# A change to a kernel

A Trainium2 kernel in Tile for eight cores. Each change is traced through the code before it is run; then its result is given, and at the end why.

## The inputs

From the reference program:

~~~python
kernel_name = 'mk_metaformer_d1_conv_nchw256_r4_a75ec5'
_drawn_inputs = setup_float32
def setup_float32(seed: int=0):
    np.random.seed(seed)
    _w = jnp.asarray
    def _rec_inputs():
        import jax
        import jax.numpy as jnp
        _gk = jax.random.key(0)
        x = 7.22e-05 + 1 * jax.random.normal(jax.random.fold_in(_gk, 1), (8, 64, 16, 16), jnp.float32)
        return x
    x = _rec_inputs()
    def _L0_conv_setup():
        import jax, jax.numpy as jnp
        import numpy as np
        key = jax.random.key(0)
        ks = jax.random.split(key, 7)
        B, C, H, W = (8, 64, 16, 16)
        Ck, Cv, Co = (32, 32, 64)
        s = lambda fan_in: 1.0 / np.sqrt(fan_in)
        return {'x': jax.random.normal(ks[0], (B, C, H, W), dtype=jnp.float32), 'w_kq': jax.random.normal(ks[1], (Ck, C), dtype=jnp.float32) * s(C), 'b_kq': jax.random.normal(ks[2], (Ck,), dtype=jnp.float32) * s(C), 'w_v': jax.random.normal(ks[3], (Cv, C), dtype=jnp.float32) * s(C), 'b_v': jax.random.normal(ks[4], (Cv,), dtype=jnp.float32) * s(C), 'w_o': jax.random.normal(ks[5], (Co, Cv), dtype=jnp.float32) * s(Cv), 'b_o': jax.random.normal(ks[6], (Co,), dtype=jnp.float32) * s(Cv)}
    _L0_conv_all = _L0_conv_setup()
    _L0_conv_in = {k: v for k, v in _L0_conv_all.items() if k in ('w_kq', 'b_kq', 'w_v', 'b_v', 'w_o', 'b_o')}
    del _L0_conv_all
    def _L0_ffn_setup():
        import jax, jax.numpy as jnp
        import numpy as np
        N_EXPERTS = 8
        TOP_K = 2
        key = jax.random.key(0)
        ks = jax.random.split(key, 5)
        B, T, C, E, H = (8, 512, 64, 8, 682)
        scale = 1.0 / np.sqrt(C)
        return {'x': jax.random.normal(ks[0], (B, T, C), dtype=jnp.float32), 'router_w': jax.random.normal(ks[1], (E, C), dtype=jnp.float32) * scale, 'w1': jax.random.normal(ks[2], (E, H, C), dtype=jnp.float32) * scale, 'w2': jax.random.normal(ks[3], (E, C, H), dtype=jnp.float32) * (1.0 / np.sqrt(H)), 'w3': jax.random.normal(ks[4], (E, H, C), dtype=jnp.float32) * scale}
    _L0_ffn_all = _L0_ffn_setup()
    _L0_ffn_in = {k: v for k, v in _L0_ffn_all.items() if k in ('router_w', 'w1', 'w2', 'w3')}
    del _L0_ffn_all
    return {'x': x, 'L0_conv_w_kq': _L0_conv_in['w_kq'], 'L0_conv_b_kq': _L0_conv_in['b_kq'], 'L0_conv_w_v': _L0_conv_in['w_v'], 'L0_conv_b_v': _L0_conv_in['b_v'], 'L0_conv_w_o': _L0_conv_in['w_o'], 'L0_conv_b_o': _L0_conv_in['b_o'], 'L0_ffn_router_w': _L0_ffn_in['router_w'], 'L0_ffn_w1': _L0_ffn_in['w1'], 'L0_ffn_w2': _L0_ffn_in['w2'], 'L0_ffn_w3': _L0_ffn_in['w3']}
def setup_float32(seed=0):
    import zlib
    import numpy as np
    out = dict(_drawn_inputs(seed))
    spreads = {}
    factors = {'L0_conv_b_kq': 4.796}
    for name, (base, spread) in spreads.items():
        noise = np.random.default_rng([zlib.crc32(name.encode()), seed]).standard_normal(out[name].shape)
        drawn = base * np.exp(spread * noise) if base else spread * noise
        out[name] = jnp.asarray(drawn.astype(out[name].dtype))
    for name, factor in factors.items():
        out[name] = (out[name] * factor).astype(out[name].dtype)
    return out
def setup_inputs():
    return {k: jnp.asarray(v).astype(jnp.bfloat16) for k, v in setup_float32(0).items()}
~~~

## The kernel

This version passes the check below.

~~~python
from concourse import mybir
F32 = mybir.dt.float32
BF = mybir.dt.bfloat16
ACT = mybir.ActivationFunctionType
OP = mybir.AluOpType
AX = mybir.AxisListType
ENG = mybir.EngineType
NE = 8
NM = 5
MAIN = 640
REM = 42
BASE0 = 0
CORES = ("core_a", "core_b", "hbm")
def input_shard_spec():
    return {
        "x": (CORES, None, None, None),
        "L0_ffn_w1": (CORES, None, None),
        "L0_ffn_w2": (CORES, None, None),
        "L0_ffn_w3": (CORES, None, None),
    }
def kernel(tc, ins, outs):
    nc = tc.nc
    ins = {k: v[tuple(slice(None) for _ in v.shape)] for k, v in ins.items()}
    out = outs[0][:, :, :, :]
    with tc.sbuf_pool(name="sb", bufs=1) as sb:
        wall = [
            sb.tile([128, NE, 384], BF, name="w13a"),
            sb.tile([128, NE, 320], BF, name="w13b"),
            sb.tile([128, NE, 384], BF, name="w2all"),
        ]
        every = sb.tile([64, NE, 256], BF, name="every")
        with tc.collective(
            replica_groups=[list(range(8))], shared_outs=[w[:] for w in wall] + [every[:]], sems=4
        ) as cc:
            with tc.manual_schedule(engines={ENG.PE, ENG.Activation, ENG.DVE, ENG.SP, ENG.Pool}):
                _body(tc, nc, sb, ins, out, cc, wall, every)
CAP = 128
def _body(tc, nc, sb, ins, out, cc, wall, every):
    x = ins["x"].rearrange("b c h w -> (b c) (h w)")
    w1, w3, w2 = (ins["L0_ffn_" + k].rearrange("e r c -> (e r) c") for k in ("w1", "w3", "w2"))
    def bcast(k, dst, src):
        inc = cc.remote_dma_broadcast_einops(dst[:], src, remote_sem=cc.sems[k], repeat="R p f -> S p R f")
        cc.wait_inc(cc.sems[k], inc, acquire=[dst[:]])
    def T(shape, dtype, name):
        return sb.tile(shape, dtype, name=name)
    xs = T([64, 256], BF, "xs")
    wkq = T([32, 64], BF, "wkq")
    wv = T([32, 64], BF, "wv")
    wo = T([64, 32], BF, "wo")
    bkq = T([32, 1], BF, "bkq")
    bv = T([32, 1], BF, "bv")
    bo = T([1, 64], BF, "bo")
    rw = T([8, 64], BF, "rw")
    w13n = [T([128, NM * 64], BF, f"wn{s}") for s in range(2)]
    w13r = [T([64, 64], BF, f"wr{s}") for s in range(2)]
    n2 = T([64, 704], BF, "n2")
    ones2 = T([128, 256], BF, "ones2")
    nc.vector.memset(ones2[:], 1.0)
    for s in range(2):
        nc.vector.memset(w13r[s][:], 0.0)
    nc.vector.memset(n2[:, 682:704], 0.0)
    nc.sync.dma_start(out=xs[:], in_=x)
    nc.scalar.dma_start(out=wkq[:], in_=ins["L0_conv_w_kq"])
    for s, w in enumerate((w1, w3)):
        nc.sync.dma_start(out=w13n[s][:], in_=w[0:MAIN].rearrange("(p m) c -> p (m c)", p=128))
    for s, w in enumerate((w1, w3)):
        nc.sync.dma_start(out=w13r[s][0:REM, :], in_=w[MAIN:682])
    nc.sync.dma_start(out=n2[:, 0:682], in_=w2)
    nc.sync.dma_start(out=rw[:], in_=ins["L0_ffn_router_w"])
    nc.sync.dma_start(out=bo[:], in_=ins["L0_conv_b_o"].unsqueeze(0))
    ident = T([128, 128], BF, "ident")
    nc.gpsimd.affine_select(
        out=ident[:], in_=ones2[:, 0:128], pattern=[[-1, 128]], compare_op=OP.is_equal, fill=0.0, base=0, channel_multiplier=1
    )
    nc.gpsimd.dma_start(out=bkq[:], in_=ins["L0_conv_b_kq"].unsqueeze(1))
    nc.gpsimd.dma_start(out=wo[:], in_=ins["L0_conv_w_o"])
    nc.gpsimd.dma_start(out=wv[:], in_=ins["L0_conv_w_v"])
    nc.gpsimd.dma_start(out=bv[:], in_=ins["L0_conv_b_v"].unsqueeze(1))
    tri = T([128, 128], BF, "tri")
    nc.gpsimd.affine_select(
        out=tri[:], in_=ones2[:, 0:128], pattern=[[1, 128]], compare_op=OP.is_ge, fill=0.0, base=0, channel_multiplier=-1
    )
    slot = T([128, 2 * CAP], BF, "slot")
    nc.gpsimd.iota(slot[:], pattern=[[1, 2 * CAP]], base=1, channel_multiplier=0, allow_small_or_imprecise_dtypes=True)
    w2r = T([128, NE, 64], BF, "w2r")
    nc.gpsimd.memset(w2r[:], 0.0)
    nc.scalar.preload_act_table_set("natural_log_exp_and_others")
    mean64 = T([64, 32], BF, "mean64")
    nc.vector.memset(mean64[:], 1.0 / 64)
    eps6 = T([128, 1], F32, "eps6")
    nc.vector.memset(eps6[:], 1e-6)
    eps5 = T([128, 1], F32, "eps5")
    nc.vector.memset(eps5[:], 1e-5)
    ones = T([1, 128], BF, "ones")
    nc.vector.memset(ones[:], 1.0)
    cen = T([64, 128], BF, "cen")
    for h in range(2):
        nc.vector.tensor_scalar(cen[:, 64 * h : 64 * h + 64], ident[0:64, 0:64], -1.0 / 64, None, op0=OP.add)
    wloc = [T([128, 384], BF, "l0"), T([128, 320], BF, "l1"), T([128, 384], BF, "l2")]
    with tc.psum_pool(name="ps1", bufs=1) as ps1:
        def pa(shape, dtype=F32):
            return ps1.tile(shape, dtype, name="pa", tag="a", bufs=7)
        p_warm = ps1.tile([128, 256], F32, name="p_warm", tag="w", bufs=1)
        def warm(n):
            for _ in range(n):
                nc.tensor.matmul(p_warm[:], lhsT=ident[:], rhs=ones2[:])
        p_xc = pa([64, 256])
        nc.tensor.matmul(p_xc[:], lhsT=cen[:, 0:64], rhs=xs[:])
        p_xc2 = pa([64, 256])
        nc.tensor.matmul(p_xc2[:], lhsT=cen[:, 0:64], rhs=xs[:])
        sq = T([64, 256], BF, "sq")
        nc.scalar.activation(sq[:], p_xc[:], ACT.Square)
        xc = T([64, 256], BF, "xc")
        nc.vector.tensor_copy(xc[:], p_xc2[:])
        p_w = pa([64, 32], BF)
        nc.tensor.transpose(p_w[:, 0:32], wkq[:], ident[0:32, 0:32])
        wkqT = T([64, 32], BF, "wkqT")
        nc.vector.tensor_copy(wkqT[:], p_w[:, 0:32])
        p_var = pa([32, 256])
        nc.tensor.matmul(p_var[:], lhsT=mean64[:], rhs=sq[:])
        p_kq = pa([32, 256])
        nc.tensor.matmul(p_kq[:], lhsT=wkqT[:], rhs=xc[:])
        p_vT = pa([128, 2])
        for i in range(2):
            nc.tensor.matmul(p_vT[:, i : i + 1], lhsT=sq[:, 128 * i : 128 * i + 128], rhs=mean64[:, 0:1])
        lr = T([32, 256], F32, "lr")
        nc.scalar.activation(lr[:], p_var[:], ACT.Ln, bias=eps6[0:32, :])
        r = T([32, 256], F32, "r")
        nc.scalar.activation(r[:], lr[:], ACT.Exp, scale=-0.5)
        lrT = T([128, 2], F32, "lrT")
        nc.scalar.activation(lrT[:], p_vT[:], ACT.Ln, bias=eps6[:])
        rT = T([128, 2], F32, "rT")
        nc.scalar.activation(rT[:], lrT[:], ACT.Exp, scale=-0.5)
        bkq32 = T([32, 1], F32, "bkq32")
        nc.vector.tensor_copy(bkq32[:], bkq[:])
        p_w13 = pa([128, 704], BF)
        for s in range(2):
            o = slice(64 * s, 64 * s + 64)
            for m in range(NM):
                nc.tensor.transpose(p_w13[o, 128 * m : 128 * m + 128], w13n[s][:, 64 * m : 64 * m + 64], ident[:])
        nc.scalar.copy(wloc[0][:], p_w13[:, 0:384])
        bcast(0, wall[0], wloc[0][:])
        p_sm = pa([128, 256], BF)
        nc.tensor.transpose(p_sm[0:32, 0:64], wo[:], ident[0:64, 0:64])
        for i in range(2):
            nc.tensor.transpose(p_sm[:, 128 + 64 * i : 192 + 64 * i], xs[:, 128 * i : 128 * i + 128], ident[0:64, 0:64])
        woT = T([32, 64], BF, "woT")
        nc.scalar.copy(woT[:], p_sm[0:32, 0:64])
        t0 = T([32, 256], BF, "t0")
        nc.vector.tensor_tensor(t0[:], p_kq[:], r[:], op=OP.mult)
        tb = T([32, 256], BF, "tb")
        nc.vector.tensor_scalar(tb[:], t0[:], bkq32[:], None, op0=OP.add)
        p_s = [pa([128, 256]) for _ in range(2)]
        for i in range(2):
            nc.tensor.matmul(p_s[i][:], lhsT=tb[:, 128 * i : 128 * i + 128], rhs=t0[:])
        p_v = pa([128, 136])
        nc.tensor.matmul(p_v[0:64, 0:64], lhsT=wv[:], rhs=woT[:])
        wvoT = T([64, 64], BF, "wvoT")
        nc.scalar.copy(wvoT[:], p_v[0:64, 0:64])
        nc.tensor.transpose(p_sm[0:64, 64:72], rw[:], ident[0:8, 0:8])
        bvb = T([32, 128], BF, "bvb")
        nc.vector.tensor_copy(bvb[:], bv[:].to_broadcast([32, 128]))
        nmx = T([128, 2], F32, "nmx")
        for i in range(2):
            nc.vector.tensor_reduce(nmx[:, i : i + 1], p_s[i][:], axis=AX.X, op=OP.max, negate=True)
        zz = T([128, 2], F32, "zz")
        rz = T([128, 2], F32, "rz")
        et = T([128, 2, 256], BF, "et")
        eT = T([128, 2, 256], BF, "eT")
        for i in range(2):
            nc.scalar.activation(
                et[:, i, :], p_s[i][:], ACT.Exp, bias=nmx[:, i : i + 1], accum_out=zz[:, i : i + 1]
            )
        rw0 = T([64, 8], BF, "rw0")
        nc.vector.tensor_copy(rw0[:], p_sm[0:64, 64:72])
        for s in range(2):
            o = slice(64 * s, 64 * s + 64)
            nc.tensor.transpose(p_w13[o, 640:704], w13r[s][:], ident[0:64, 0:64])
        nc.scalar.copy(wloc[1][:], p_w13[:, 384:704])
        bcast(1, wall[1], wloc[1][:])
        p_vv = pa([128, 2, 64])
        for i in range(2):
            nc.tensor.matmul(p_vv[:, i, :], lhsT=xc[:, 128 * i : 128 * i + 128], rhs=wvoT[:])
        nc.tensor.matmul(p_v[:, 64:128], lhsT=bvb[:], rhs=woT[:], start=True, stop=False)
        nc.tensor.matmul(p_v[:, 64:128], lhsT=ones[:], rhs=bo[:], start=False, stop=True)
        nc.tensor.matmul(p_v[:, 128:136], lhsT=cen[:], rhs=rw0[:])
        vT = T([128, 2, 64], BF, "vT")
        for i in range(2):
            nc.vector.tensor_scalar(vT[:, i, :], p_vv[:, i, :], rT[:, i : i + 1], None, op0=OP.mult)
        t32 = T([128, 2, 64], F32, "t32")
        p_eT = []
        for i in range(2):
            p = pa([128, 2, 128], BF)
            p_eT.append(p)
            for j in range(2):
                nc.tensor.transpose(p[:, j, :], et[:, i, 128 * j : 128 * j + 128], ident[:])
            nc.vector.tensor_copy(eT[:, i, :], p[:].rearrange("p a b -> p (a b)"))
            nc.vector.reciprocal(rz[:, i : i + 1], zz[:, i : i + 1])
        rwT = T([128, 2, 8], BF, "rwT")
        nc.vector.tensor_copy(rwT[:, 0, :], p_v[:, 128:136])
        bb = T([128, 64], F32, "bb")
        nc.vector.tensor_copy(bb[:], p_v[:, 64:128])
        xTb = T([128, 2, 64], F32, "xTb")
        nc.vector.tensor_tensor(
            xTb[:],
            p_sm[:, 128:256].rearrange("p (a c) -> p a c", a=2),
            bb[:].unsqueeze(1).to_broadcast([128, 2, 64]),
            op=OP.add,
        )
        nc.vector.tensor_tensor(rwT[:, 1, :], p_v[:, 128:136], rwT[:, 0, :], op=OP.subtract)
        p_o = []
        for i in range(2):
            p = pa([128, 64])
            p_o.append(p)
            for j in range(2):
                nc.tensor.matmul(
                    p[:], lhsT=eT[:, i, 128 * j : 128 * j + 128], rhs=vT[:, j, :], start=(j == 0), stop=(j == 1)
                )
        for i in range(2):
            nc.vector.scalar_tensor_tensor(
                t32[:, i, :], p_o[i][:], rz[:, i : i + 1], xTb[:, i, :], op0=OP.mult, op1=OP.add
            )
        p_w2 = pa([128, 384], BF)
        for m in range(NM):
            nc.tensor.transpose(p_w2[:, 64 * m : 64 * m + 64], n2[:, m:MAIN:NM], ident[0:64, 0:64])
        for h in range(2):
            nc.tensor.transpose(p_w2[64 * h : 64 * h + 64, 320:384], n2[:, MAIN:704], ident[0:64, 0:64])
        warm(2)
        td = T([128, 2, 2, 64], BF, "td")
        nc.scalar.copy(td[:, :, 0, :], t32[:])
        st = T([128, 2, 6], F32, "st")
        mv = T([128, 2, 2], F32, "mv")
        for i in range(2):
            nc.vector.bn_stats(st[:, i, :], t32[:, i, :])
        nc.vector.tensor_tensor(td[:, :, 1, :], t32[:], td[:, :, 0, :], op=OP.subtract)
        for i in range(2):
            nc.vector.bn_aggr(mv[:, i, :], st[:, i, :])
        p_t = pa([128, 2, 128], BF)
        for i in range(2):
            nc.tensor.transpose(p_t[:, i, :], td[:, i, :, :], ident[:])
        warm(2)
        lr2 = T([128, 2], F32, "lr2")
        nc.scalar.activation(lr2[:], mv[:, :, 1], ACT.Ln, bias=eps5[:])
        rs = T([128, 2], F32, "rs")
        nc.scalar.activation(rs[:], lr2[:], ACT.Exp, scale=-0.5)
        nc.scalar.copy(wloc[2][:], p_w2[:])
        bcast(2, wall[2], wloc[2][:])
        nc.scalar.preload_act_table_set("silu_and_others")
        hlT = T([128, 256], BF, "hlT")
        nc.vector.tensor_copy(hlT[:], p_t[:].rearrange("p a b -> p (a b)"))
        p_l = pa([128, 2, 8])
        for i in range(2):
            for j in range(2):
                nc.tensor.matmul(
                    p_l[:, i, :], lhsT=hlT[:, 128 * i : 128 * i + 128], rhs=rwT[:, j, :], start=(j == 0), stop=(j == 1)
                )
        warm(4)
        tn = T([128, 2, 2, 64], BF, "tn")
        for i in range(2):
            nc.vector.tensor_scalar(
                tn[:, i],
                t32[:, i, :].unsqueeze(1).to_broadcast([128, 2, 64]),
                mv[:, i, 0:1],
                rs[:, i : i + 1],
                op0=OP.subtract,
                op1=OP.mult,
            )
        top = T([128, 2, 8], F32, "top")
        for i in range(2):
            nc.vector.max(top[:, i, :], p_l[:, i, :])
        msk = T([128, 2, 8], BF, "msk")
        nc.vector.tensor_tensor(msk[:], p_l[:], top[:, :, 1:2].to_broadcast([128, 2, 8]), op=OP.is_ge)
        p_c = pa([128, 2, 8])
        nc.tensor.matmul(p_c[:, 0, :], lhsT=tri[:], rhs=msk[:, 0, :])
        nc.tensor.matmul(p_c[:, 1, :], lhsT=tri[:], rhs=msk[:, 1, :], start=True, stop=False)
        nc.tensor.matmul(p_c[:, 1, :], lhsT=ones2[:, 0:128], rhs=msk[:, 0, :], start=False, stop=True)
        p_n = pa([1, 8])
        for i in range(2):
            nc.tensor.matmul(p_n[:], lhsT=ones2[:, 0:1], rhs=msk[:, i, :], start=(i == 0), stop=(i == 1))
        warm(4)
        d = T([128, 2, 8], F32, "d")
        for i in range(2):
            nc.vector.tensor_scalar(
                d[:, i, :], p_l[:, i, :], top[:, i, 0:1], rs[:, i : i + 1], op0=OP.subtract, op1=OP.mult
            )
        th = T([128, 2, 8], F32, "th")
        nc.scalar.activation(th[:], d[:], ACT.Tanh, scale=0.5)
        rank = T([128, 2, 8], F32, "rank")
        nc.vector.tensor_tensor(rank[:], p_c[:], msk[:], op=OP.mult)
        cnt = T([1, 1], mybir.dt.int32, "cnt")
        nc.vector.tensor_reduce(cnt[:], p_n[:], axis=AX.X, op=OP.max)
        P = T([128, 2, NE, CAP], BF, "P")
        def onehot(eng, e, base):
            for i in range(2):
                eng.tensor_scalar(
                    P[:, i, e, :], slot[:, base : base + CAP], rank[:, i, e : e + 1], None, op0=OP.is_equal
                )
        for e in range(6):
            onehot(nc.vector, e, BASE0)
        for e in range(6, 8):
            onehot(nc.gpsimd, e, BASE0)
        den = T([128, 2, 8], F32, "den")
        nc.vector.tensor_scalar(den[:], th[:], -1.0, 1.0, op0=OP.mult, op1=OP.add)
        nc.vector.reciprocal(den[:], den[:])
        ee = T([128, 2, 2, 8], F32, "ee")
        nc.vector.scalar_tensor_tensor(ee[:, 0], th[:], 1.0, den[:], op0=OP.add, op1=OP.mult)
        nc.vector.tensor_tensor(ee[:, 1], ee[:, 0], msk[:], op=OP.mult)
        sums = T([128, 2, 2], F32, "sums")
        nc.vector.tensor_reduce(sums[:], ee[:], axis=AX.X, op=OP.add)
        S = T([128, 2], F32, "S")
        nc.vector.scalar_tensor_tensor(S[:], sums[:, 0], 1e-9, sums[:, 1], op0=OP.mult, op1=OP.add)
        nc.vector.reciprocal(S[:], S[:])
        g = T([128, 2, 8], BF, "g")
        nc.vector.tensor_tensor(g[:], ee[:, 1], S[:].unsqueeze(2).to_broadcast([128, 2, 8]), op=OP.mult)
    for h in range(2):
        o = slice(64 * h, 64 * h + 64)
        nc.gpsimd.tensor_copy(w2r[o, h::2, :], wall[2][o, h::2, 320:384])
    def wcol(e, m):
        return wall[0][:, e, 128 * m : 128 * m + 128] if m < 3 else wall[1][:, e, 128 * (m - 3) : 128 * m - 256]
    units = []
    for q in range(4):
        for e in (2 * q, 2 * q + 1):
            for m in range(NM):
                units.append([(e, wcol(e, m), slice(0, 128), wall[2][:, e, 64 * m : 64 * m + 64], m)])
        units.append(
            [(e, wall[1][:, e, 256:320], slice(64 * (e % 2), 64 * (e % 2) + 64), w2r[:, e, :], NM) for e in (2 * q, 2 * q + 1)]
        )
    NG = 11
    gs = T([128, NE], F32, "gs")
    PT = T([128, NE, 256], BF, "PT")
    X = T([128, NE, CAP], BF, "X")
    hs = T([128, 44, CAP], BF, "hs")
    hm = T([128, 44, CAP], BF, "hm")
    ys = T([128, NE, 64], BF, "ys")
    BUFS = {"h1": 2, "m": 3, "y": 2, "o": 1}
    with tc.psum_pool(name="ps2", bufs=1, reuse_waits="tile") as ps2:
        def gather(q, tag, copy):
            pX = ps2.tile([128, 2, CAP], F32, name="pX", tag=tag, bufs=BUFS[tag])
            for i in range(2):
                nc.tensor.matmul(
                    pX[:], lhsT=tn[:, i], rhs=P[:, i, 2 * q : 2 * q + 2, :], start=(i == 0), stop=(i == 1)
                )
            copy(X[:, 2 * q : 2 * q + 2, :], pX[:])
        def spread(q, copy):
            pT = ps2.tile([128, 2, 2, 128], BF, name="pT", tag="m", bufs=3)
            for e in range(2):
                for i in range(2):
                    nc.tensor.transpose(pT[:, e, i, :], P[:, i, 2 * q + e, :], ident[:])
            copy(PT[:, 2 * q : 2 * q + 2, :], pT[:].rearrange("p a b c -> p a (b c)"))
        def slot_gates():
            pg = ps2.tile([128, NE], F32, name="pg", tag="m", bufs=3)
            for e in range(NE):
                for i in range(2):
                    nc.tensor.matmul(
                        pg[:, e : e + 1], lhsT=P[:, i, e, :], rhs=g[:, i, e : e + 1], start=(i == 0), stop=(i == 1)
                    )
            nc.scalar.copy(gs[:], pg[:])
        def hidden(k):
            p1 = ps2.tile([128, 4, CAP], F32, name="p1", tag="h1", bufs=2)
            p3 = ps2.tile([128, 4, CAP], F32, name="p3", tag="m", bufs=3)
            for a in range(4):
                for e, w, cols, w2s, m in units[4 * k + a]:
                    nc.tensor.matmul(p1[cols, a, :], lhsT=w[0:64], rhs=X[0:64, e, :])
                    nc.tensor.matmul(p3[cols, a, :], lhsT=w[64:128], rhs=X[64:128, e, :])
            u = slice(4 * k, 4 * k + 4)
            nc.scalar.activation(hs[:, u, :], p1[:], ACT.Silu)
            nc.vector.tensor_tensor(hm[:, u, :], p3[:], hs[:, u, :], op=OP.mult)
        pye = {}
        def ymm(k):
            for u in range(4 * k, 4 * k + 4):
                q, j = divmod(u, 11)
                if j == 0:
                    pye[q] = ps2.tile([128, 2, 64], F32, name="p_ye", tag="y", bufs=2)
                for e, w, cols, w2s, m in units[u]:
                    nc.tensor.matmul(
                        pye[q][:, e % 2, :], lhsT=hm[:, u, :], rhs=w2s,
                        start=(j == 0), stop=(m == NM and e % 2 == 1),
                    )
                if j == 10:
                    for e in (2 * q, 2 * q + 1):
                        nc.scalar.mul(ys[:, e, :], pye[q][:, e % 2, :], gs[:, e : e + 1])
        def overflow():
            for e in range(NE):
                onehot(nc.vector, e, CAP - BASE0)
            slot_gates()
            for q in range(4):
                gather(q, "m", nc.vector.tensor_copy)
                spread(q, nc.vector.tensor_copy)
            for k in range(NG):
                hidden(k)
                ymm(k)
            p_f = ps2.tile([128, 2, 64], F32, name="p_f", tag="h1", bufs=2)
            for i in range(2):
                for e in range(NE):
                    nc.tensor.matmul(
                        p_f[:, i, :], lhsT=PT[:, e, 128 * i : 128 * i + 128], rhs=ys[:, e, :],
                        start=(e == 0), stop=(e == NE - 1),
                    )
            nc.vector.tensor_tensor(t32[:], t32[:], p_f[:], op=OP.add)
            nc.vector.tensor_copy(td[:, :, 0, :], t32[:])
            nc.vector.tensor_tensor(td[:, :, 1, :], t32[:], td[:, :, 0, :], op=OP.subtract)
        def combine(q):
            for e in (2 * q, 2 * q + 1):
                nc.tensor.matmul(p_y[0][:], lhsT=ys[:, e, :], rhs=PT[:, e, :], start=False, stop=(e == NE - 1))
        p_y = [None]
        for q, tag in enumerate(("y", "y", "o", "h1")[0:2]):
            gather(q, tag, nc.scalar.copy)
        for k in range(NG):
            hidden(k)
            if k == 0:
                gather(2, "o", nc.scalar.copy)
                gather(3, "y", nc.scalar.copy)
            if k == 1:
                slot_gates()
            if k >= 2:
                ymm(k - 2)
            if k in (2, 4, 6, 8):
                spread(k // 2 - 1, nc.scalar.copy)
            if k == 3:
                p_y[0] = ps2.tile([64, 256], F32, name="p_y", tag="o", bufs=1)
                for j in range(2):
                    for i in range(2):
                        nc.tensor.matmul(
                            p_y[0][:, 128 * i : 128 * i + 128], lhsT=td[:, i, j, :], rhs=ident[:],
                            start=(i == 0 and j == 0), stop=False,
                        )
            if k in (5, 8):
                combine((k - 5) // 3)
        ymm(NG - 2)
        combine(2)
        ymm(NG - 1)
        combine(3)
        p_y = p_y[0]
        yo = T([64, 256], BF, "yo")
        nc.vector.tensor_copy(yo[:], p_y[:])
    bcast(3, every, yo[:])
    o4 = out.rearrange("r c h w -> c r (h w)")
    for i, eng in enumerate((nc.sync, nc.scalar)):
        eng.dma_start(out=o4[32 * i : 32 * i + 32], in_=every[32 * i : 32 * i + 32, :, :])
~~~

## The check

Each version is built for the chip and then run in the instruction-level simulator with its race detector on. The run must end, and the outputs must be finite and agree with the reference within bounds. A version can fail by a data race, a semaphore race, a deadlock, NaN or inf, wrong values, a read of memory that it has not written, or a refusal by the build. The simulator fills memory that was never written with NaN and refuses most reads of bytes that still belong to an earlier tile. Tile gives a tile its slot at its first write; tiles of one tag take their slots in the order in which the code first writes them, while other ready work may be reordered; a deadlock over slots is found when the kernel is built.

## Change 1, to the kernel above

~~~diff
--- before.py
+++ after.py
@@ -417,6 +417,12 @@
             if k in (2, 4, 6, 8):
                 spread(k // 2 - 1, nc.scalar.copy)
             if k == 3:
+                many = nc.values_load(
+                    cnt[0:1, 0:1], engines=[ENG.PE, ENG.Activation, ENG.DVE], min_val=0, max_val=256,
+                    skip_runtime_bounds_check_because="a count of 256 tokens",
+                )
+                with tc.If(many > CAP):
+                    overflow()
                 p_y[0] = ps2.tile([64, 256], F32, name="p_y", tag="o", bufs=1)
                 for j in range(2):
                     for i in range(2):
~~~

### Trace

1. The diff has one hunk, at `if k == 3:`. It adds `nc.values_load(cnt[0:1, 0:1], ...)` on PE, Activation and DVE, then `tc.If(many > CAP)` around `overflow()`, ahead of `p_y[0]`. The call touches P, gs, X, PT, hs, hm, ys, t32, td, the dict `pye`, and PSUM tags m, h1 and y.

2. Is `cnt` written before the load? `nc.vector.tensor_reduce(cnt[:], p_n[:], axis=AX.X, op=OP.max)` writes one int32 from p_n, the per-expert token counts, long before k=3. It lies in SBUF. The name and the written bytes agree, so this closes.

3. Are the operations in the branch on engines that hold the register? `onehot(nc.vector, ...)`, gathers and spreads with `nc.vector.tensor_copy`, `slot_gates` with scalar, `hidden` and `ymm` on PE, ACT and DVE. No Pool or SP instruction is inside. Closed.

4. Is the branch taken? The parent only serves ranks 1 to 128 (`base=1` in the iota, BASE0=0) and passes. A larger count would drop tokens there. With 256 tokens, top 2 and 8 experts, the mean is 64. Not taken is the likely case.

5. What if it were taken? At k=3 only hidden(0..3) and ymm(0..1) have run. `onehot(nc.vector, e, CAP - BASE0)` overwrites P, and gather overwrites X with ranks 129 to 256. Main hidden(4..10) would then read that X, and the later spreads that P. The main result would be wrong on that path as well.

6. Does a branch that is not taken leave the main pass alone? Its Python still runs at trace time. Main state first: at k=2, ymm(0) covers u=0..3; at u=0, j=0, `pye[0]` becomes a tile of tag y. At k=3, ymm(1) covers u=4..7 into it. The group of q=0 ends only at u=10, so it is open when the hunk begins.

7. In overflow, `ymm(k)` runs for k=0..10, u=0..43. At u=0, 11, 22 and 33, `pye[q] = ps2.tile(...)` sets entries 0 to 3 of the same dict, replacing main's `pye[0]`. After the call, `pye[0]` names the tile made inside the If.

8. Main k=4: ymm(2) covers u=8..11. For u=8, q=0 and j=8, so no new tile is made; the matmul goes to `pye[0]`, the branch's tile, with `start=False`. At u=10, `nc.scalar.mul(ys[:, e, :], pye[q][:, e % 2, :], gs[:, e : e + 1])` reads that tile for e=0 and 1. The sums of u=0..7 remain in the main tile, which nothing reads. Expert 0 (u=0..4) is lost apart from its remainder in u=10, and expert 1 loses u=5..7.

9. Could the branch's tile land in the same slot? Tag y has two slots. First writes in order: gather 0, gather 1, gather 3, main pye[0], then branch pye[0]. Taking the slots in turn gives 0, 1, 0, 1, 0. The branch tile then falls on the bank of gather 3, not on the open sum. The printed lines do not fix the allocator's choice; reuse of the main tile's own slot would hide the fault.

10. What does the start=False matmul find? Gather 3 wrote 256 fp32 columns on 128 partitions, so bits of columns 0..127 are set. The Trainium skill's PSUM page says a matmul without `first_mm` adds where the bit is set. Units 8, 9 and 10 therefore add onto gathered X values: finite, order one, unrelated. A check on stale tile bytes might object first, at the accumulation.

11. Do four branch tiles fit two slots? Branch pye[0] stays live until main u=10, after the If. Branch pye[1], [2], [3] can pass through the other slot one after another if any free slot serves; strict rotation would make pye[2] wait for pye[0], a cycle. Free-pool allocation avoids it.

12. Remaining: u=11 makes a fresh main pye[1], and u=22 and 33 fresh ones, so q=1..3 recover. `p_y` on tag o follows gather 2 and is seeded by td, unchanged when skipped. Only ys of experts 0 and 1 is corrupted, and combine(0) carries it to the output with gates far from zero.

13. Forecast: the rebinding of `pye[0]` is certain at trace time, and finite wrong output is the likeliest result. A slot cycle at build or a stale-byte refusal are the lesser alternatives, and a lucky slot is the way to a pass.

Verdict before the run: it gives wrong values (chance of passing: 13 in 100).

### Result

The version read memory that it had not written, or went out of bounds.

~~~text
concourse.bass_interp.WorkerFailure: Worker process crashed during simulation: 1 (exit code 1), 3 (exit code 1), 4 (exit code 1), 5 (exit code 1), 7 (exit code 1), 8 (exit code 1)
Worker 1 raised RuntimeError: Attempt to read data for psum tensor p_ye_583 (id: 49) accessed memory that's potentially conflicting with
- pX_416 (line 338, id: 28)
(The other workers' errors are in this exception's `raised`, and on stderr.)
~~~

## Trying a fix

Steps 7 to 10 found this: p_ye_583 fits the branch's `pye[0]`, whose bytes belong to gather's pX_416. Step 5 adds lost P and X. A repair must keep live main state outside `overflow()`; running it before the first gather, then restoring P, supplies that.

~~~diff
--- before.py
+++ after.py
@@ -398,4 +398,6 @@
                     )
             nc.vector.tensor_tensor(t32[:], t32[:], p_f[:], op=OP.add)
+            for e in range(NE):
+                onehot(nc.vector, e, BASE0)
             nc.vector.tensor_copy(td[:, :, 0, :], t32[:])
             nc.vector.tensor_tensor(td[:, :, 1, :], t32[:], td[:, :, 0, :], op=OP.subtract)
@@ -403,4 +405,10 @@
             for e in (2 * q, 2 * q + 1):
                 nc.tensor.matmul(p_y[0][:], lhsT=ys[:, e, :], rhs=PT[:, e, :], start=False, stop=(e == NE - 1))
+        many = nc.values_load(
+            cnt[0:1, 0:1], engines=[ENG.PE, ENG.Activation, ENG.DVE], min_val=0, max_val=256,
+            skip_runtime_bounds_check_because="a count of 256 tokens",
+        )
+        with tc.If(many > CAP):
+            overflow()
         p_y = [None]
         for q, tag in enumerate(("y", "y", "o", "h1")[0:2]):
@@ -418,10 +426,4 @@
                 spread(k // 2 - 1, nc.scalar.copy)
             if k == 3:
-                many = nc.values_load(
-                    cnt[0:1, 0:1], engines=[ENG.PE, ENG.Activation, ENG.DVE], min_val=0, max_val=256,
-                    skip_runtime_bounds_check_because="a count of 256 tokens",
-                )
-                with tc.If(many > CAP):
-                    overflow()
                 p_y[0] = ps2.tile([64, 256], F32, name="p_y", tag="o", bufs=1)
                 for j in range(2):
~~~

Main u=0 now binds `pye[0]` after the branch, and main rebuilds X, gs, PT, hs, hm and ys; P is restored inside, and td is ready before its seed. Tag y holds no open sum at the branch, so two slots serve. The new risk is that the first uses of the ps2 banks and of `wall` are traced inside a skipped arm, so the join must keep their waits. A pass is likelier than not. Chance of passing: 77 in 100.

The patched version passed the check.

The run confirms that the arm before the first gather passes the check; it does not test the three hunks apart or show a taken arm, and the patched version was not run on a chip. The patch cures the fault and keeps the overflow pass. The forecast's "first uses of ... `wall`" is false for `wall[2]`: the `w2r` copies read it earlier. Saving `pye` at k=3 would mend only the rebinding.

## Why change 1 failed

The deciding rule is in the stated check: most reads of bytes that still belong to an earlier tile are refused. A skipped arm leaves its tile unwritten, although tracing has already put that tile in the dict. Before the change `overflow()` was never called, so every `pye[q]` was bound by main alone and its first matmul had `start=True`.

A chip would be harmed too (not run). By the Trainium skill's PSUM page, a matmul without `first_mm` adds where the bit is set, here onto gather 3's values, while the sums of u=0..7 are left in the abandoned tile. Why workers 2 and 6 are not listed is not shown.

The trace in hindsight. Steps 7 to 9 reached the cause, down to the slot: the message bears out "The branch tile then falls on the bank of gather 3". Step 10 wrote "A check on stale tile bytes might object first" and left it there, and step 13 ranked wrong values above it. On a skipped arm the branch's tile has no write before u=8, so the refusal precedes any comparison of outputs.

Step 9's "The printed lines do not fix the allocator's choice" was fair, but any slot last held by another tile gives the same refusal, the main tile's slot included. So step 9's "reuse of the main tile's own slot would hide the fault" is false, and so is step 13's "a lucky slot is the way to a pass". The cycle in step 11 did not occur, since the version was built and simulated.

Step 5's second fault, P and X overwritten on a taken branch, is real in the code, though nothing printed shows it run. Its list is short: a taken branch at k=3 also overwrites gs, the part of PT from spread(0), and the hm units 8 to 15 that ymm(2) and ymm(3) still have to read. The patched version removes it: its arm comes before main's gathers and writes P again from BASE0 before it ends.

To carry over. When a conditional arm calls a helper that stores tiles in a Python dict, check whether later code reads that dict: tracing rebinds it even when the arm is skipped. Most reads of a tile written only in the skipped arm, an accumulating matmul where the bits are set included, are then refused as stale where its bytes still belong to an earlier tile, before any values are compared.
